# Transformer decoder layer with self-attention, cross-attention, feed-forward block and layer norms

A Trainium2 kernel in raw Bass, and a series of changes to it. Each change is traced through the code, then its result is given.

The eight 128-row blocks of the residual stream live in `xs`, and five instruction streams (`sp`, `pe`, `act`, `pool`, `dve`) carry them through self-attention, cross-attention over eight head groups and a feed-forward block of seven weight pieces. PE multiplies and transposes into eight PSUM banks, ACT and DVE split operands into a rounded part and a remainder, Pool normalises probabilities and computes `rstd`, and SP issues the loads and stores. Softmax state (`prob`, `rmax`, `nbias`, `rsum`, `rinv`) alternates between two slots by unit number. Order between engines comes from counting semaphores, raised by `then_inc` on the producer and awaited through `need`, which skips a wait on an integer of zero or less. `ln_done` starts at `LN0` = 1 from the `csum3` memset and then counts 24 layer norms, eight after each of the three sublayers.

## The inputs

The reference program's inputs, by name, type and shape:

~~~text
x: float32 [8, 128, 512]
ctx_4096: float32 [8, 128, 512]
L0_attn_w_qkv: float32 [512, 768]
L0_attn_w_o: float32 [512, 512]
L0_xattn_Wq: float32 [4096, 512]
L0_xattn_Wk: float32 [1024, 512]
L0_xattn_Wv: float32 [1024, 512]
L0_xattn_Wd: float32 [512, 4096]
L0_ffn_w1: float32 [1792, 512]
L0_ffn_mean_w1: float32 [1792, 512]
L0_ffn_w2: float32 [512, 1792]
L0_ffn_mean_w2: float32 [512, 1792]
L0_ffn_w3: float32 [1792, 512]
L0_ffn_mean_w3: float32 [1792, 512]
~~~

## The kernel

This version passes the check below. Parts that the changes do not touch are left out, as marked.

~~~python
from contextlib import ExitStack
import numpy as np
import concourse.bass as bass
from concourse import mybir
F32 = mybir.dt.float32
F32R = mybir.dt.float32r
ALU = mybir.AluOpType
ACT = mybir.ActivationFunctionType
AXX = mybir.AxisListType.X
P = 128
NB = 8
DM = 512
KT = DM // P
NG = 8
NE = 4
HD = 16
QKV = 768
INTER = 1792
PIECE = 256
NP = INTER // PIECE
NCO = 28
COW = NP * 1024 // NCO
SELF_SCALE = 0.25
CROSS_SCALE = float(P) ** -0.5
NEG = -3.0e38
EPS = 1e-5
C_ID, C_MASK, C_BM, C_COS, C_SIN, C_HALF, C_EPS, C_POW, C_ONE = 0, 128, 256, 264, 280, 296, 298, 299, 300
C_ALL = 428
def need(eng, sem, value):
    if not (isinstance(value, int) and value <= 0):
        eng.wait_ge(sem, value)
def bcast(ap, n, inner):
    if inner:
        a = ap.rearrange("p (a b) -> p a b", b=1)
        return a.to_broadcast([a.shape[0], a.shape[1], n])
    a = ap.rearrange("p (b a) -> p b a", b=1)
    return a.to_broadcast([a.shape[0], n, a.shape[2]])
def decoder_layer(nc, consts_d, x_d, xT_d, ctxT_d, wkv_d, wqkv_d, wo_d, wq_d, wd_d, fw_d, fm_d, out_d):
    with ExitStack() as ctx:
        def sb(name, shape, dt=F32, stack=ctx):
            return stack.enter_context(nc.sbuf_tensor(name, shape, dt))
# ... lines 42 to 50 left out
        ones = consts[:, C_ONE:C_ONE + P]
        xs = sb("xs", [P, NB, DM])
        csum = sb("csum", [P, NCO, 3])
        csum3 = sb("csum3", [P, 4])
        coeff = sb("coeff", [P, 3])
        stats = sb("stats", [P, NB, 6])
        moments = sb("moments", [P, NB, 2])
        varep = sb("varep", [P, NB])
        rstd = sb("rstd", [P, NB])
        rmax = sb("rmax", [P, 2, NE])
        nbias = sb("nbias", [P, 2, NE])
        rsum = sb("rsum", [P, 2, NE])
        rinv = sb("rinv", [P, 2, NE])
        gate_mark = sb("gate_mark", [P, 1])
        prob = sb("prob", [P, 2, NE, P])
        with ExitStack() as r_kv:
            kT = sb("kT", [P, NG, NB * P], F32, r_kv)
            vv = sb("vv", [P, NB, NG * P], F32, r_kv)
            with ExitStack() as r1:
                wk_h = sb("wk_h", [P, KT, 1024], F32R, r1)
                wk_l = sb("wk_l", [P, KT, 1024], F32R, r1)
            with ExitStack() as r1:
                wqkv_h = sb("wqkv_h", [P, KT, QKV], F32R, r1)
# ... lines 74 to 138 left out
        bank = [ctx.enter_context(nc.psum_tensor(f"bank{i}", [P, 512], F32)) for i in range(8)]
        def sem(name):
            return ctx.enter_context(nc.semaphore(name))
# ... lines 142 to 160 left out
        pv_ready, oT_h_ready, oT_l_ready = sem("pv_ready"), sem("oT_h_ready"), sem("oT_l_ready")
        oT_used, oproj_ready, y_done = sem("oT_used"), sem("oproj_ready"), sem("y_done")
        stats_done, moments_done, varep_done = sem("stats_done"), sem("moments_done"), sem("varep_done")
        rstd_ready, ln_done = sem("rstd_ready"), sem("ln_done")
        xnT_turned, xnT_h_ready, xnT_l_ready = sem("xnT_turned"), sem("xnT_h_ready"), sem("xnT_l_ready")
        wq_in, wd_in = [sem(f"wq_in{i}") for i in range(2)], [sem(f"wd_in{i}") for i in range(NE)]
# ... lines 167 to 171 left out
        cross_pv, aT_h_ready, aT_l_ready = sem("cross_pv"), sem("aT_h_ready"), sem("aT_l_ready")
        cross_y, cross_added = sem("cross_y"), sem("cross_added")
        x2T_turned, x2T_h_ready, x2T_l_ready = sem("x2T_turned"), sem("x2T_h_ready"), sem("x2T_l_ready")
        f_in, fd_ready, sign_ready, wf_ready = sem("f_in"), sem("fd_ready"), sem("sign_ready"), sem("wf_ready")
        w13_h_ready, w13_l_ready = sem("w13_h_ready"), sem("w13_l_ready")
        w2_h_ready, w2_l_ready = sem("w2_h_ready"), sem("w2_l_ready")
        gu_ready, silu_done, hf_done = sem("gu_ready"), sem("silu_done"), sem("hf_done")
        hT_h_ready, hT_l_ready = sem("hT_h_ready"), sem("hT_l_ready")
        ffn_ready, ffn_added, out_done = sem("ffn_ready"), sem("ffn_added"), sem("out_done")
        def slot_of(b, g):
            return b * 8 + g
        LN0 = 1
        A_UNITS = NB * NG
        block = ctx.enter_context(nc.Block())
        @block.sync
        def _(sp):
            def co_load(n):
                if n >= 2:
                    need(sp, co_sub, n - 1)
                cols = bass.ts(n % 4, COW)
                sp.dma_start(cw[:, n % 2], fw_d[n // 4][:, :, cols]).then_inc(co_in[n % 2], 16)
                sp.dma_start(cm[:, n % 2], fm_d[n // 4][:, :, cols]).then_inc(co_in[n % 2], 16)
# ... lines 194 to 215 left out
            def wo_load(c):
                if c >= 2:
                    need(sp, wo_ready, c - 1)
                sp.dma_start(wo_r[:, c % 2, :], wo_d[:, c, :]).then_inc(wo_in[c % 2], 16)
            def x_load(b):
                need(sp, x_l_ready, b)
                sp.dma_start(xT_r[:, :, :], xT_d[b]).then_inc(x_in, 16)
            def res_load(b):
                need(sp, y_done, b)
                sp.dma_start(res[:, :], x_d[b]).then_inc(res_in, 16)
            wo_load(0)
# ... lines 227 to 230 left out
            with sp.Fori(2, NB) as b:
                x_load(b)
                res_load(b - 1)
            def wq_load(g, e):
                need(sp, wq_l_ready, 4 * g + e - 1)
                sp.dma_start(wq_r[:, e % 2, :], wq_d[g * NE + e]).then_inc(wq_in[e % 2], 16)
            def wd_load(g, e):
                need(sp, wd_l_ready, 4 * (g - 1) + e + 1)
                sp.dma_start(wd_r[:, e, :], wd_d[g * NE + e]).then_inc(wd_in[e], 16)
            need(sp, qkv_ready, NB)
            wq_load(0, 0)
            wq_load(0, 1)
            for e in range(NE):
                wd_load(0, e)
            res_load(NB - 1)
            wq_load(0, 2)
            wq_load(0, 3)
            with sp.Fori(1, NG) as g:
                wq_load(g, 0)
                wq_load(g, 1)
                for e in range(NE):
                    wd_load(g, e)
                wq_load(g, 2)
                wq_load(g, 3)
            def f_load(p):
                if not (isinstance(p, int) and p == 0):
                    need(sp, wf_ready, 3 * p)
                sp.dma_start(fw[:, :, :], fw_d[p]).then_inc(f_in, 16)
                sp.dma_start(fm[:, :, :], fm_d[p]).then_inc(f_in, 16)
            need(sp, vg_ready, 8 * NG)
            f_load(0)
            with sp.Fori(1, NP) as p:
                f_load(p)
            for b in range(NB):
                need(sp, ln_done, LN0 + 2 * NB + b + 1)
                sp.dma_start(out_d[b], xs[:, b, :]).then_inc(out_done, 16)
            sp.wait_ge(out_done, 16 * NB)
        @block.tensor
        def _(pe):
            def split_product(out, lh, ll, rh, rl, first, last):
                pe.matmul(out, lh, rh, start=first, stop=False)
                pe.matmul(out, lh, rl, start=False, stop=False)
                return pe.matmul(out, ll, rh, start=False, stop=last)
            need(pe, consts_in, 16)
# ... lines 275 to 299 left out
            need(pe, v_copied, 16)
            pe.matmul(bank[7][:, 0:4], ones, csum3[:, 0:4], start=True, stop=True).then_inc(cototal_ready, 1)
            def project_qkv(b):
                need(pe, x_h_ready, b + 1)
# ... lines 304 to 311 left out
            def turn_block(b, j):
# ... lines 313 to 315 left out
                pe.transpose(bank[j % 2][:, 0:P], q_tok[:, bass.ts(j, P)], ident)
                pe.transpose(bank[j % 2][:, P:2 * P], k_rep[:, bass.ts(j, P)], ident).then_inc(blkT_ready, 1)
            def self_scores(b, g):
                s, j = slot_of(b, g), g // 2
# ... lines 320 to 322 left out
                pe.matmul(bank[2 + g % 2][:, :], qT[:, j, :],
                          bd[:, j, bass.ts(g % 2, NE), :], start=True, stop=True).then_inc(scores_ready, 1)
            def turn_probs(s, g):
                need(pe, norm_done, s + 1)
# ... lines 327 to 330 left out
            def self_values(b, q):
                need(pe, pT_copied, 8 * b + 4 * q + 4)
                need(pe, v_two_ready, b + 1)
                need(pe, oT_l_ready, 2 * b + q)
                for j in range(4):
                    mm = pe.matmul(bank[6][32 * j:32 * j + 32, :],
                                   v_two[:, 4 * q + j, :, :].rearrange("p a d -> p (a d)"),
                                   pT[:, j, :], start=True, stop=True)
                mm.then_inc(pv_ready, 1)
            def self_out(b, q):
                need(pe, oT_l_ready, 2 * b + q + 1)
                need(pe, wo_ready, 4 * q + 4)
                if q == 0:
                    need(pe, y_done, b)
                    need(pe, coeff_ready, 1)
                for e in range(NE):
                    pe.matmul(bank[7][:, :], oT_h[:, e, :], wo_s[:, 4 * q + e, :],
                              start=(q == 0 and e == 0), stop=False)
                    mm = pe.matmul(bank[7][:, :], oT_l[:, e, :], wo_s[:, 4 * q + e, :],
                                   start=False, stop=(q == 1 and e == NE - 1))
                mm.then_inc(oT_used, 1)
            def self_iteration(b, first, last):
                for g in range(8):
                    s = slot_of(b, g)
                    if g < 7:
                        self_scores(b, g + 1)
                    elif not last:
                        self_scores(b + 1, 0)
                    if g == 0 and not first:
                        self_values(b - 1, 1)
                    if g == 4:
                        self_values(b, 0)
                    turn_probs(s, g)
                    if g == 1 and not first:
                        self_out(b - 1, 1)
                    if g == 5:
                        self_out(b, 0)
                    if not last:
                        if g == 2:
                            project_qkv(b + 1)
                        if g >= 5:
                            turn_block(b + 1, g - 5)
                        if g == 7:
                            turn_block(b + 1, 3)
# ... lines 375 to 378 left out
                turn_block(0, j)
            self_scores(0, 0)
            self_iteration(0, True, False)
            with pe.Fori(1, NB - 1) as b:
                self_iteration(b, False, False)
            self_iteration(NB - 1, False, True)
            self_values(NB - 1, 1)
            self_out(NB - 1, 1)
            def turn_rows(b, lns, ready):
                need(pe, ln_done, LN0 + lns)
                for k in range(KT):
                    mm = pe.transpose(bank[b][:, bass.ts(k, P)], xs[:, b, bass.ts(k, P)], ident)
                mm.then_inc(ready, 1)
            def q_tile(g, r):
                n, h, e = 8 * g + r, r // 4, r % 4
                need(pe, q_copied, n)
                need(pe, wq_l_ready, 4 * g + e + 1)
                for k in range(KT):
                    tok = bass.ts(h, 512)
                    mm = split_product(bank[0][:, :], wq_h[:, e, k, :], wq_l[:, e, k, :], xnT_h[:, k, tok],
                                       xnT_l[:, k, tok], k == 0, k == KT - 1)
                mm.then_inc(q_ready, 1)
            def cross_scores(g, b):
# ... lines 402 to 404 left out
                for e in range(NE):
                    mm = pe.matmul(bank[1 + b % 2][:, bass.ts(e, P)], qc[:, e, bass.ts(b, P)],
                                   kT[:, g, bass.ts(b, P)], start=(e == 0), stop=(e == NE - 1),
                                   skip_group_check=True)
                mm.then_inc(scores_ready, 1)
# ... lines 410 to 434 left out
            def cross_iteration(g, first, last):
                for b in range(NB):
                    s = 8 * g + b
                    cross_turn(s, b)
                    if b < 7:
                        cross_scores(g, b + 1)
                    elif not last:
                        cross_scores(g + 1, 0)
                    if b > 0:
                        cross_out(g, b - 1)
                    elif not first:
                        cross_out(g - 1, 7)
                    cross_values(s, b)
                    if b < 3:
                        q_tile(g, 5 + b)
                    elif not last:
                        q_tile(g + 1, b - 3)
# ... lines 452 to 493 left out
            def ffn_piece(p, first):
                gate_up(p, 0, 0)
                gate_up(p, 0, 1)
                if not first:
                    ffn_out(p - 1, 1)
                if first:
                    need(pe, x2T_h_ready, 8)
                    need(pe, x2T_l_ready, 8)
                gate_up(p, 1, 0)
                gate_up(p, 1, 1)
                ffn_out(p, 0)
# ... lines 505 to 511 left out
        def _(act):
            def wkv_round(c):
                need(act, wkv_in[c % 2], 16 * (c // 2 + 1))
                dst = wk_h if c < 4 else wv_h
                act.activation(dst[:, c % 4, :], wkv_r[:, c % 2, :], ACT.Copy).then_inc(wkv_h_ready, 1)
# ... lines 517 to 521 left out
            def key_out(h, i):
                need(act, kv_ready, 16 * h + i + 1)
                act.activation(kT[:, i, bass.ts(h, 512)], bank[i][:, :], ACT.Copy).then_inc(k_copied, 1)
            wkv_round(0)
            for j in range(4):
# ... lines 527 to 541 left out
            def x_round(b):
                need(act, x_in, 16 * (b + 1))
                need(act, qkv_ready, b)
                act.activation(xT_h[:, :, :], xT_r[:, :, :], ACT.Copy).then_inc(x_h_ready, 1)
# ... lines 546 to 553 left out
            def block_out(b, j):
                need(act, blkT_ready, 4 * b + j + 1)
                need(act, scores_ready, 8 * (b - 1) + 2 * j + 2)
                act.activation(qT[:, j, :], bank[j % 2][:, 0:P], ACT.Copy).then_inc(qT_ready, 1)
            def exps(s, i, scale):
                need(act, nbias_ready, s + 1)
# ... lines 560 to 574 left out
            def self_iteration(b, first, last):
                for g in range(8):
                    s = slot_of(b, g)
                    if not (last and g == 7):
                        exps(s + 1, (g + 1) % 2, SELF_SCALE)
                    if g == 0 and not first:
                        heads_round(b - 1, 1)
                    if g == 4:
                        heads_round(b, 0)
                    self_turned(b, g)
                    if g == 0 and not last:
                        x_round(b + 1)
                    if not last:
                        if g >= 5:
                            block_out(b + 1, g - 5)
                        if g == 7:
                            block_out(b + 1, 3)
                    if first and g < 4:
                        wo_round(2 * g)
                        wo_round(2 * g + 1)
# ... lines 595 to 604 left out
            def rows_round(b, turned, dst, ready):
                need(act, turned, b + 1)
                act.activation(dst[:, :, bass.ts(b, P)], bank[b][:, :].rearrange("p (k t) -> p k t", k=KT),
                               ACT.Copy).then_inc(ready, 1)
# ... lines 609 to 616 left out
            def q_out(g, r, first):
                n, h, e = 8 * g + r, r // 4, r % 4
                need(act, q_ready, n + 1)
                if not first:
                    need(act, scores_ready, A_UNITS + 8 * (g - 1) + 4 * h + 4)
                act.activation(qc[:, e, bass.ts(h, 512)], bank[0][:, :], ACT.Copy).then_inc(q_copied, 1)
            def probs_round(s, b):
                need(act, pT_ready, A_UNITS + s + 1)
                need(act, cross_pv, s)
                act.activation(pT_h[:, :], bank[3 + b % 2][:, :], ACT.Copy).then_inc(pT_h_ready, 1)
            def attended_round(s, b):
                need(act, cross_pv, s + 1)
                need(act, cross_y, s - 1)
                act.activation(aT_h[:, b % 2, :], bank[5][:, :], ACT.Copy).then_inc(aT_h_ready, 1)
            def cross_iteration(g, first, last):
                for b in range(NB):
                    s = 8 * g + b
                    probs_round(s, b)
                    if not (last and b == 7):
                        exps(A_UNITS + s + 1, (b + 1) % 2, CROSS_SCALE)
                    attended_round(s, b)
                    if b == 0 and not first:
                        for e in range(NE):
                            wd_round(g, e, False)
                    if b < 3:
                        q_out(g, 5 + b, first)
                    elif not last:
                        q_out(g + 1, b - 3, False)
                    if last and 3 <= b <= 5:
                        sign(0, b - 3)
            def sign(p, m):
                n = 3 * p + m
                need(act, fd_ready, n + 1)
                act.activation(fd[:, m % 2, :], fd[:, m % 2, :], ACT.Sign).then_inc(sign_ready, 1)
# ... lines 651 to 676 left out
            def ffn_piece(p, first, last):
                for u in range(4):
                    gate(p, u)
                    hidden_round(p, u, first)
                    if u < 3 and not last:
                        sign(p + 1, u)
# ... lines 683 to 687 left out
        def _(pool):
            def normalise(s, i):
                need(pool, rinv_ready, s + 1)
                pool.tensor_tensor(prob[:, i], prob[:, i], bcast(rinv[:, i, :], P, True), ALU.mult)\
                    .then_inc(norm_done, 1)
            def rope_sums(b):
                need(pool, rope_ready, b + 1)
                need(pool, blkT_ready, 4 * b)
                pool.tensor_tensor(q_tok[:, :], rope1[:, 0:512], rope2[:, 0:512], ALU.add).then_inc(qk_ready, 1)
                k1, k2 = (r[:, 512:640].rearrange("p (g a d) -> p g a d", a=1, d=HD).to_broadcast([P, NG, NE, HD])
                          for r in (rope1, rope2))
                pool.tensor_tensor(k_rep[:, :].rearrange("p (g e d) -> p g e d", g=NG, e=NE), k1, k2, ALU.add)\
                    .then_inc(qk_ready, 1)
            def deviation(n, b, count=1):
                need(pool, varep_done, n + 1)
                pool.tensor_tensor(rstd[:, b:b + count], varep[:, b:b + count],
                                   cpow.to_broadcast([P, count]), ALU.pow).then_inc(rstd_ready, 1)
            def co_subtract(n):
                need(pool, co_in[n % 2], 32 * (n // 2 + 1))
                need(pool, co_sum, n - 1)
                pool.tensor_tensor(cd[:, n % 2], cw[:, n % 2], cm[:, n % 2], ALU.subtract).then_inc(co_sub, 1)
            def self_iteration(b, first, last):
                for g in range(8):
                    normalise(slot_of(b, g), g % 2)
                    if g == 3 and not first:
                        deviation(b - 1, 0)
                    if g == 4 and not last:
                        rope_sums(b + 1)
            need(pool, consts_in, 16)
            for n in range(NCO):
                co_subtract(n)
            need(pool, kv_ready, 32)
            rope_sums(0)
            self_iteration(0, True, False)
            with pool.Fori(1, NB - 1) as b:
                self_iteration(b, False, False)
            self_iteration(NB - 1, False, True)
            def wq_rest(g, e):
                need(pool, wq_h_ready, 4 * g + e + 1)
                pool.tensor_tensor(wq_l[:, e, :, :].rearrange("p k d -> p (k d)"), wq_r[:, e % 2, :],
                                   wq_h[:, e, :, :].rearrange("p k d -> p (k d)").bitcast(F32), ALU.subtract)\
                    .then_inc(wq_l_ready, 1)
            def difference(p, m):
                n = 3 * p + m
                if m == 0:
                    need(pool, f_in, 32 * (p + 1))
                need(pool, wf_ready, n - 1)
                pool.tensor_tensor(fd[:, m % 2, :], fw[:, m, :], fm[:, m, :], ALU.subtract).then_inc(fd_ready, 1)
            def cross_iteration(g, first, last):
                for b in range(NB):
                    s = 8 * g + b
                    if not (last and b == 7):
                        normalise(A_UNITS + s + 1, (b + 1) % 2)
                    if b < NE and not last:
                        wq_rest(g + 1, b)
                    if last and b >= 2:
                        deviation(NB + b - 2, b - 2)
                    if last and 3 <= b <= 5:
                        difference(0, b - 3)
            for e in range(NE):
                wq_rest(0, e)
            deviation(NB - 1, 0)
            normalise(A_UNITS, 0)
            cross_iteration(0, True, False)
            with pool.Fori(1, NG - 1) as g:
                cross_iteration(g, False, False)
            cross_iteration(NG - 1, False, True)
            deviation(2 * NB - 2, NB - 2)
            deviation(2 * NB - 1, NB - 1)
            with pool.Fori(1, NP) as p:
                for m in range(3):
                    difference(p, m)
            for n, b in ((0, 0), (1, 4)):
                deviation(2 * NB + n, b, 4)
        @block.vector
        def _(dve):
            def co_reduce(n):
                need(dve, co_sub, n + 1)
                dve.tensor_reduce(csum[:, n, :], cd[:, n % 2], AXX, ALU.add, apply_absolute_value=True)\
                   .then_inc(co_sum, 1)
            need(dve, consts_in, 16)
            def wkv_rest(c):
                need(dve, wkv_h_ready, c + 1)
                h, l = (wk_h, wk_l) if c < 4 else (wv_h, wv_l)
                dve.tensor_tensor(l[:, c % 4, :], wkv_r[:, c % 2, :], h[:, c % 4, :].bitcast(F32), ALU.subtract)\
                   .then_inc(wkv_l_ready, 1)
            def ctx_rest(h, j):
# ... lines 775 to 778 left out
            def value_out(h, i):
                need(dve, kv_ready, 16 * h + 8 + i + 1)
                dve.tensor_copy(vv[:, 4 * h + i // 2, bass.ts(i % 2, 512)], bank[i][:, :]).then_inc(v_copied, 1)
            wkv_rest(0)
            for j in range(4):
# ... lines 784 to 796 left out
            for k in range(KT):
                need(dve, wqkv_h_ready, k + 1)
                dve.tensor_tensor(wqkv_l[:, k, :], wqkv_r[:, k % 2, :], wqkv_h[:, k, :].bitcast(F32), ALU.subtract)\
                   .then_inc(wqkv_l_ready, 1)
            for i in range(8):
                value_out(1, i)
                co_reduce(19 + i)
            for n in range(27, NCO):
                co_reduce(n)
            need(dve, co_sum, NCO)
            dve.memset(csum3[:, 3:4], 0.0).then_inc(ln_done, LN0)
            dve.tensor_reduce(csum3[:, 0:3], csum[:, :, :].rearrange("p n m -> p m n"), AXX, ALU.add)\
               .then_inc(cototal_ready, 1)
            need(dve, cototal_ready, 2)
            dve.tensor_scalar(coeff[:, :], bank[7][:, 0:3], 1.0 / (INTER * DM), None, ALU.mult)\
               .then_inc(coeff_ready, 1)
            def x_rest(b):
                need(dve, x_h_ready, b + 1)
                dve.tensor_tensor(xT_l[:, :, :], xT_r[:, :, :], xT_h[:, :, :].bitcast(F32), ALU.subtract)\
                   .then_inc(x_l_ready, 1)
            def wo_rest(c):
                need(dve, wo_t_ready, c + 1)
                dve.scalar_tensor_tensor(out=wo_s[:, c, :], in0=wo_r[:, c % 2, :], scalar=half[:, 0:1],
                                         in1=wo_t[:, :], op0=ALU.mult, op1=ALU.add).then_inc(wo_ready, 1)
            def rope(b):
                need(dve, qkv_ready, b + 1)
# ... lines 823 to 829 left out
                    dve.tensor_tensor(r2[:, :, 0:8], src[:, :, 8:16], bcast(rsin[:, 0:8], n, False), ALU.mult)
                    dve.tensor_tensor(r2[:, :, 8:16], src[:, :, 0:8], bcast(rsin[:, 8:16], n, False), ALU.mult)
                dve.tensor_copy(v_tok[:, :], bank[1][:, P:2 * P]).then_inc(rope_ready, 1)
            def values_twice(b):
                need(dve, rope_ready, b + 1)
                need(dve, pv_ready, 2 * b)
                v = v_tok[:, :].rearrange("p (g a d) -> p g a d", a=1, d=HD).to_broadcast([P, NG, 2, HD])
                dve.tensor_copy(v_two[:, :, :, :], v).then_inc(v_two_ready, 1)
            def block_diagonal(b, j):
                need(dve, qT_ready, 4 * b + j + 1)
                need(dve, scores_ready, 8 * (b - 1) + 2 * j + 2)
                dve.tensor_tensor(bd[:, j, :, :], bcast(bank[j % 2][:, P:2 * P], 8, False),
                                  bcast(bmask, P, True), ALU.mult).then_inc(bd_ready, 1)
            def mask_and_max(s, i, score_bank, scale):
                need(dve, scores_ready, s + 1)
                need(dve, pT_ready, s - 1)
                dve.memset(gate_mark[:, :], 0.0)
                for e in range(NE):
                    m = dve.tensor_tensor_reduce(prob[:, i, e, :], score_bank[:, bass.ts(e, P)], cmask, 1.0,
                                                 -3.4e38, ALU.add, ALU.max, rmax[:, i, e:e + 1])
                m.then_inc(masked, 1)
                need(dve, masked, s + 1)
                dve.tensor_scalar(nbias[:, i, :], rmax[:, i, :], -scale, None, ALU.mult).then_inc(nbias_ready, 1)
            def inverse_sums(s, i):
                need(dve, exp_done, s + 1)
                need(dve, norm_done, s - 1)
                dve.reciprocal(rinv[:, i, :], rsum[:, i, :]).then_inc(rinv_ready, 1)
            def heads_rest(b, q):
                need(dve, oT_h_ready, 2 * b + q + 1)
                dve.tensor_tensor(oT_l[:, :, :].rearrange("p e t -> p (e t)"), bank[6][:, :],
                                  oT_h[:, :, :].rearrange("p e t -> p (e t)").bitcast(F32), ALU.subtract)\
                   .then_inc(oT_l_ready, 1)
            def moments_of(n, b, i, rows_ready, count):
                need(dve, rows_ready, count)
                if i == 0:
                    need(dve, ln_done, LN0 + n)
                dve.memset(gate_mark[:, :], 0.0)
                dve.bn_stats(stats[:, i, :], xs[:, b, :]).then_inc(stats_done, 1)
                need(dve, stats_done, n + 1)
                dve.memset(gate_mark[:, :], 0.0)
                dve.bn_aggr(moments[:, i, :], stats[:, i, :]).then_inc(moments_done, 1)
                need(dve, moments_done, n + 1)
                dve.tensor_scalar(varep[:, i:i + 1], moments[:, i, 1:2], EPS, None, ALU.add).then_inc(varep_done, 1)
            def layer_norm(n, b, i):
                need(dve, rstd_ready, n + 1)
                dve.tensor_scalar(xs[:, b, :], xs[:, b, :], moments[:, i, 0:1], rstd[:, i:i + 1], ALU.subtract,
                                  ALU.mult).then_inc(ln_done, 1)
            def self_residual(b):
                need(dve, oT_used, 2 * b + 2)
                need(dve, res_in, 16 * (b + 1))
                dve.tensor_tensor(xs[:, b, :], bank[7][:, :], res[:, :], ALU.add).then_inc(y_done, 1)
            def self_iteration(b, first, last):
                for g in range(8):
                    s = slot_of(b, g)
                    inverse_sums(s, g % 2)
                    if not (last and g == 7):
                        mask_and_max(s + 1, (g + 1) % 2, bank[2 + (g + 1) % 2], SELF_SCALE)
                    if g == 0 and not first:
                        heads_rest(b - 1, 1)
                    if g == 4:
                        heads_rest(b, 0)
                    if not first:
                        if g == 1:
                            values_twice(b)
                        if g == 2:
                            self_residual(b - 1)
                            moments_of(b - 1, b - 1, 0, y_done, b)
                        if g == 4:
                            layer_norm(b - 1, b - 1, 0)
                    if first and g < 4:
                        wo_rest(2 * g)
                        wo_rest(2 * g + 1)
                    if not last:
                        if g == 1:
                            x_rest(b + 1)
                        if g == 3:
                            rope(b + 1)
                        if g >= 5:
                            block_diagonal(b + 1, g - 5)
                        if g == 7:
                            block_diagonal(b + 1, 3)
# ... lines 911 to 913 left out
            for j in range(4):
                block_diagonal(0, j)
            mask_and_max(0, 0, bank[2], SELF_SCALE)
            self_iteration(0, True, False)
            with dve.Fori(1, NB - 1) as b:
                self_iteration(b, False, False)
            self_iteration(NB - 1, False, True)
            heads_rest(NB - 1, 1)
            self_residual(NB - 1)
            moments_of(NB - 1, NB - 1, 0, y_done, NB)
            def rows_rest(b, h_ready, h, l, ready):
                need(dve, h_ready, b + 1)
                tok = bass.ts(b, P)
                dve.tensor_tensor(l[:, :, tok], bank[b][:, :].rearrange("p (k t) -> p k t", k=KT),
                                  h[:, :, tok].bitcast(F32), ALU.subtract).then_inc(ready, 1)
            def wq_round(g, e, first):
                need(dve, wq_in[e % 2], 16 * (2 * g + e // 2 + 1))
                if not first:
                    need(dve, q_ready, 8 * (g - 1) + 4 + e + 1)
                dve.tensor_copy(wq_h[:, e, :, :].rearrange("p k d -> p (k d)"), wq_r[:, e % 2, :])\
                   .then_inc(wq_h_ready, 1)
            def wd_rest(g, e):
                need(dve, wd_h_ready, 4 * g + e + 1)
                dve.tensor_tensor(wd_l[:, e, :], wd_r[:, e, :], wd_h[:, e, :].bitcast(F32), ALU.subtract)\
                   .then_inc(wd_l_ready, 1)
            def values_split(g, b, first):
                s = 8 * g + b
                if not first:
                    need(dve, cross_pv, s - 7)
                src = vv[:, b, bass.ts(g, P)]
                dve.tensor_copy(vg_h[:, b, :], src).then_inc(vg_h_ready, 1)
                need(dve, vg_h_ready, s + 1)
                dve.tensor_tensor(vg_l[:, b, :], src, vg_h[:, b, :].bitcast(F32), ALU.subtract)\
                   .then_inc(vg_ready, 1)
            def probs_rest(s, b):
                need(dve, pT_h_ready, s + 1)
                dve.tensor_tensor(pT_l[:, :], bank[3 + b % 2][:, :], pT_h[:, :].bitcast(F32), ALU.subtract)\
                   .then_inc(pT_l_ready, 1)
            def attended_rest(s, b):
                need(dve, aT_h_ready, s + 1)
                dve.tensor_tensor(aT_l[:, b % 2, :], bank[5][:, :], aT_h[:, b % 2, :].bitcast(F32),
                                  ALU.subtract).then_inc(aT_l_ready, 1)
            def cross_add(g, b):
                s = 8 * g + b
                need(dve, cross_y, s + 1)
                need(dve, ln_done, LN0 + b + 1)
                dve.tensor_tensor(xs[:, b, :], bank[6 + b % 2][:, :], xs[:, b, :], ALU.add)\
                   .then_inc(cross_added, 1)
            def rebuild(p, m):
                n = 3 * p + m
                need(dve, sign_ready, n + 1)
                if m < 2:
                    need(dve, w13_l_ready, 2 * p)
                else:
                    need(dve, w2_l_ready, p)
                dve.scalar_tensor_tensor(out=wf[:, m, :], in0=fd[:, m % 2, :], scalar=coeff[:, m:m + 1],
                                         in1=fm[:, m, :], op0=ALU.mult, op1=ALU.add).then_inc(wf_ready, 1)
            def w13_split(p, c, first):
                need(dve, wf_ready, 3 * p + 2)
                if not first:
                    need(dve, gu_ready, 4 * (p - 1) + 3 + c)
                i = bass.ts(c, P)
                for m in range(2):
                    src = wf[:, m, :].rearrange("p (k i) -> p k i", k=KT)[:, :, i]
# ... lines 978 to 983 left out
            def w2_split(p, first):
                need(dve, wf_ready, 3 * p + 3)
                if not first:
                    need(dve, ffn_ready, 8 * p)
                h, l = (w[:, :, :].rearrange("p c n -> p (c n)") for w in (w2_h, w2_l))
                dve.tensor_copy(h, wf[:, 2, :]).then_inc(w2_h_ready, 1)
                need(dve, w2_h_ready, p + 1)
                dve.tensor_tensor(l, wf[:, 2, :], h.bitcast(F32), ALU.subtract).then_inc(w2_l_ready, 1)
            def cross_iteration(g, first, last):
                for b in range(NB):
                    s = 8 * g + b
                    if not (last and b == 7):
                        mask_and_max(A_UNITS + s + 1, (b + 1) % 2, bank[1 + (b + 1) % 2], CROSS_SCALE)
                    probs_rest(s, b)
                    if b > 0:
                        cross_add(g, b - 1)
                    elif not first:
                        cross_add(g - 1, 7)
                    if not (last and b == 7):
                        inverse_sums(A_UNITS + s + 1, (b + 1) % 2)
                    attended_rest(s, b)
                    if b == 0 and not first:
                        for e in range(NE):
                            wd_rest(g, e)
                    if not last:
                        if b < NE:
                            wq_round(g + 1, b, False)
                        values_split(g + 1, b, False)
                    else:
                        if b >= 1:
                            moments_of(NB + b - 1, b - 1, b - 1, cross_added, s)
                        if b >= 2:
                            layer_norm(NB + b - 2, b - 2, b - 2)
                        if 3 <= b <= 5:
                            rebuild(0, b - 3)
                        if b >= 6:
                            w13_split(0, b - 6, True)
            need(dve, qkv_ready, NB)
            for e in range(NE):
                wq_round(0, e, True)
            for b in range(NB):
                values_split(0, b, True)
            layer_norm(NB - 1, NB - 1, 0)
            for b in range(NB):
                rows_rest(b, xnT_h_ready, xnT_h, xnT_l, xnT_l_ready)
            for e in range(NE):
                wd_rest(0, e)
            mask_and_max(A_UNITS, 0, bank[1], CROSS_SCALE)
            inverse_sums(A_UNITS, 0)
            cross_iteration(0, True, False)
            with dve.Fori(1, NG - 1) as g:
                cross_iteration(g, False, False)
            cross_iteration(NG - 1, False, True)
            layer_norm(2 * NB - 2, NB - 2, NB - 2)
            cross_add(NG - 1, 7)
            moments_of(2 * NB - 1, NB - 1, NB - 1, cross_added, 64)
            layer_norm(2 * NB - 1, NB - 1, NB - 1)
            w2_split(0, True)
            for b in range(NB):
                rows_rest(b, x2T_h_ready, x2T_h, x2T_l, x2T_l_ready)
            def hidden(p, u):
                need(dve, silu_done, 4 * p + u + 1)
                need(dve, hT_l_ready, 4 * p + u - 1)
                dve.tensor_tensor(hf[:, u % 2, :], bank[2 + u % 2][:, :], silu[:, u % 2, :], ALU.mult)\
                   .then_inc(hf_done, 1)
            def hidden_rest(p, u):
                need(dve, hT_h_ready, 4 * p + u + 1)
                dve.tensor_tensor(hT_l[:, u // 2, u % 2, :], hf[:, u % 2, :],
                                  hT_h[:, u // 2, u % 2, :].bitcast(F32), ALU.subtract).then_inc(hT_l_ready, 1)
            def ffn_add(p, h, t):
                n, b = 8 * p + 4 * h + t, 4 * h + t
                need(dve, ffn_ready, n + 1)
                need(dve, ln_done, LN0 + 2 * NB)
                dve.tensor_tensor(xs[:, b, :], bank[4 + t][:, :], xs[:, b, :], ALU.add).then_inc(ffn_added, 1)
            def ffn_piece(p, first, last):
                for u in range(4):
                    hidden(p, u)
                    hidden_rest(p, u)
                    if u == 1 and not first:
                        for t in range(4):
                            ffn_add(p - 1, 1, t)
                        w2_split(p, False)
                    if not last:
                        if u < 3:
                            rebuild(p + 1, u)
                        if u >= 2:
                            w13_split(p + 1, u - 2, False)
                for t in range(4):
                    ffn_add(p, 0, t)
# ... lines 1073 to 1076 left out
            for h in range(2):
                n = 2 * NB + 4 * h
                for t in range(4):
# ... lines 1080 to 1082 left out
                    need(dve, ffn_added, 8 * NP - 8 + b + 1)
                    dve.bn_stats(stats[:, b, :], xs[:, b, :]).then_inc(stats_done, 1)
                for t in range(4):
                    need(dve, stats_done, n + t + 1)
                    dve.bn_aggr(moments[:, 4 * h + t, :], stats[:, 4 * h + t, :]).then_inc(moments_done, 1)
                need(dve, moments_done, n + 4)
                dve.tensor_scalar(varep[:, 4 * h:4 * h + 4], moments[:, 4 * h:4 * h + 4, 1], EPS, None, ALU.add)\
                   .then_inc(varep_done, 1)
                need(dve, rstd_ready, 2 * NB + h + 1)
                for b in range(4 * h, 4 * h + 4):
                    dve.tensor_scalar(xs[:, b, :], xs[:, b, :], moments[:, b, 0:1], rstd[:, b:b + 1],
                                      ALU.subtract, ALU.mult).then_inc(ln_done, 1)
def constants():
    c = np.zeros((P, C_ALL), np.float32)
# ... lines 1097 to 1112 left out
def kernel(x, ctx_4096, L0_attn_w_qkv, L0_attn_w_o, L0_xattn_Wq, L0_xattn_Wk, L0_xattn_Wv, L0_xattn_Wd,
# ... lines 1114 to 1116 left out
    def arr(a):
        return np.asarray(a)
# ... lines 1119 to 1122 left out
    def w13(w):
        return arr(w).reshape(NP, PIECE, KT, P).transpose(0, 3, 2, 1).reshape(NP, P, 1024)
    def w2(w):
        return arr(w).T.reshape(NP, 2, P, DM).transpose(0, 2, 1, 3).reshape(NP, P, 1024)
# ... lines 1127 to 1143 left out
    args = [nc.dram_tensor(n, a.shape, mybir.dt.from_np(a.dtype), kind="ExternalInput").ap()
            for n, a in arrays.items()]
    out = nc.dram_tensor("out", (NB, P, DM), F32, kind="ExternalOutput").ap()
# ... lines 1147 to 1150 left out
~~~

## The check

Each version is built for the chip and then run in the instruction-level simulator with its race detector on. The run must end, and the outputs must be finite and agree with the reference within bounds. A version can fail by a data race (a PSUM bank conflict among them), a semaphore race, a deadlock, NaN or inf, wrong values, a read of memory that it has not written, or a refusal by the build. The simulator fills memory that was never written with NaN and refuses most reads of bytes that still belong to an earlier tile.

## Change 1, to the kernel above

~~~diff
--- before.py
+++ after.py
@@ -180,7 +180,6 @@
         ffn_ready, ffn_added, out_done = sem("ffn_ready"), sem("ffn_added"), sem("out_done")
         def slot_of(b, g):
             return b * 8 + g
-        LN0 = 1
         A_UNITS = NB * NG
         block = ctx.enter_context(nc.Block())
         @block.sync
@@ -262,7 +261,7 @@
             with sp.Fori(1, NP) as p:
                 f_load(p)
             for b in range(NB):
-                need(sp, ln_done, LN0 + 2 * NB + b + 1)
+                need(sp, ln_done, 2 * NB + b + 1)
                 sp.dma_start(out_d[b], xs[:, b, :]).then_inc(out_done, 16)
             sp.wait_ge(out_done, 16 * NB)
         @block.tensor
@@ -385,7 +384,7 @@
             self_values(NB - 1, 1)
             self_out(NB - 1, 1)
             def turn_rows(b, lns, ready):
-                need(pe, ln_done, LN0 + lns)
+                need(pe, ln_done, lns)
                 for k in range(KT):
                     mm = pe.transpose(bank[b][:, bass.ts(k, P)], xs[:, b, bass.ts(k, P)], ident)
                 mm.then_inc(ready, 1)
@@ -804,7 +803,7 @@
             for n in range(27, NCO):
                 co_reduce(n)
             need(dve, co_sum, NCO)
-            dve.memset(csum3[:, 3:4], 0.0).then_inc(ln_done, LN0)
+            dve.memset(csum3[:, 3:4], 0.0)
             dve.tensor_reduce(csum3[:, 0:3], csum[:, :, :].rearrange("p n m -> p m n"), AXX, ALU.add)\
                .then_inc(cototal_ready, 1)
             need(dve, cototal_ready, 2)
@@ -843,7 +842,6 @@
             def mask_and_max(s, i, score_bank, scale):
                 need(dve, scores_ready, s + 1)
                 need(dve, pT_ready, s - 1)
-                dve.memset(gate_mark[:, :], 0.0)
                 for e in range(NE):
                     m = dve.tensor_tensor_reduce(prob[:, i, e, :], score_bank[:, bass.ts(e, P)], cmask, 1.0,
                                                  -3.4e38, ALU.add, ALU.max, rmax[:, i, e:e + 1])
@@ -862,7 +860,7 @@
             def moments_of(n, b, i, rows_ready, count):
                 need(dve, rows_ready, count)
                 if i == 0:
-                    need(dve, ln_done, LN0 + n)
+                    need(dve, ln_done, n)
                 dve.memset(gate_mark[:, :], 0.0)
                 dve.bn_stats(stats[:, i, :], xs[:, b, :]).then_inc(stats_done, 1)
                 need(dve, stats_done, n + 1)
@@ -956,7 +954,7 @@
             def cross_add(g, b):
                 s = 8 * g + b
                 need(dve, cross_y, s + 1)
-                need(dve, ln_done, LN0 + b + 1)
+                need(dve, ln_done, b + 1)
                 dve.tensor_tensor(xs[:, b, :], bank[6 + b % 2][:, :], xs[:, b, :], ALU.add)\
                    .then_inc(cross_added, 1)
             def rebuild(p, m):
@@ -1053,7 +1051,7 @@
             def ffn_add(p, h, t):
                 n, b = 8 * p + 4 * h + t, 4 * h + t
                 need(dve, ffn_ready, n + 1)
-                need(dve, ln_done, LN0 + 2 * NB)
+                need(dve, ln_done, 2 * NB)
                 dve.tensor_tensor(xs[:, b, :], bank[4 + t][:, :], xs[:, b, :], ALU.add).then_inc(ffn_added, 1)
             def ffn_piece(p, first, last):
                 for u in range(4):
~~~

The change drops the `LN0` offset, so that `ln_done` counts only layer norm completions, and removes the `gate_mark` memset from `mask_and_max`. Two things are to be checked: whether every wait on `ln_done` still names the count reached by the layer norm it depends on, and whether the waits left in `mask_and_max` order its writes of `prob`, `rmax` and `nbias` after all earlier readers.

With `LN0` at 1, `ln_done` stood at 1 + k after k layer norms. The `csum3` memset now adds nothing, so it stands at k, and each printed wait has lost the same 1: `turn_rows` waits for `lns`, `cross_add` for `b + 1`, `ffn_add` for 16, the stores for 17 to 24. `moments_of` waits for `n`, and at n = 0 no layer norm precedes it. Each wait names the same layer norm. The memset stays ahead of the `tensor_reduce` that raises `cototal_ready` on DVE's strict FIFO queue.

Unit s uses slot s % 2, last held by unit s - 2. `exps` starts after `nbias_ready`, `inverse_sums` after `exp_done`, `normalise` after `rinv_ready`, and `turn_probs` after `norm_done`. `need(dve, pT_ready, s - 1)` therefore closes this chain for unit s - 2: `prob` is transposed, `exps` has read `nbias`, and `rmax` was read by the `tensor_scalar` that raised `nbias_ready`. The deleted memset wrote a buffer outside the chain.

Verdict: it passes the check.

Result: the version passed the check.

## Change 2, on top of change 1

~~~diff
--- before.py
+++ after.py
@@ -61,7 +61,6 @@
         nbias = sb("nbias", [P, 2, NE])
         rsum = sb("rsum", [P, 2, NE])
         rinv = sb("rinv", [P, 2, NE])
-        gate_mark = sb("gate_mark", [P, 1])
         prob = sb("prob", [P, 2, NE, P])
         with ExitStack() as r_kv:
             kT = sb("kT", [P, NG, NB * P], F32, r_kv)
@@ -241,9 +240,9 @@
             wq_load(0, 1)
             for e in range(NE):
                 wd_load(0, e)
-            res_load(NB - 1)
             wq_load(0, 2)
             wq_load(0, 3)
+            res_load(NB - 1)
             with sp.Fori(1, NG) as g:
                 wq_load(g, 0)
                 wq_load(g, 1)
@@ -745,7 +744,7 @@
                         difference(0, b - 3)
             for e in range(NE):
                 wq_rest(0, e)
-            deviation(NB - 1, 0)
+            deviation(NB - 1, NB - 1)
             normalise(A_UNITS, 0)
             cross_iteration(0, True, False)
             with pool.Fori(1, NG - 1) as g:
@@ -835,7 +834,7 @@
                 v = v_tok[:, :].rearrange("p (g a d) -> p g a d", a=1, d=HD).to_broadcast([P, NG, 2, HD])
                 dve.tensor_copy(v_two[:, :, :, :], v).then_inc(v_two_ready, 1)
             def block_diagonal(b, j):
-                need(dve, qT_ready, 4 * b + j + 1)
+                need(dve, blkT_ready, 4 * b + j + 1)
                 need(dve, scores_ready, 8 * (b - 1) + 2 * j + 2)
                 dve.tensor_tensor(bd[:, j, :, :], bcast(bank[j % 2][:, P:2 * P], 8, False),
                                   bcast(bmask, P, True), ALU.mult).then_inc(bd_ready, 1)
@@ -857,20 +856,17 @@
                 dve.tensor_tensor(oT_l[:, :, :].rearrange("p e t -> p (e t)"), bank[6][:, :],
                                   oT_h[:, :, :].rearrange("p e t -> p (e t)").bitcast(F32), ALU.subtract)\
                    .then_inc(oT_l_ready, 1)
-            def moments_of(n, b, i, rows_ready, count):
+            def moments_of(n, b, rows_ready, count):
                 need(dve, rows_ready, count)
-                if i == 0:
-                    need(dve, ln_done, n)
-                dve.memset(gate_mark[:, :], 0.0)
-                dve.bn_stats(stats[:, i, :], xs[:, b, :]).then_inc(stats_done, 1)
+                need(dve, ln_done, n)
+                dve.bn_stats(stats[:, b, :], xs[:, b, :]).then_inc(stats_done, 1)
                 need(dve, stats_done, n + 1)
-                dve.memset(gate_mark[:, :], 0.0)
-                dve.bn_aggr(moments[:, i, :], stats[:, i, :]).then_inc(moments_done, 1)
+                dve.bn_aggr(moments[:, b, :], stats[:, b, :]).then_inc(moments_done, 1)
                 need(dve, moments_done, n + 1)
-                dve.tensor_scalar(varep[:, i:i + 1], moments[:, i, 1:2], EPS, None, ALU.add).then_inc(varep_done, 1)
-            def layer_norm(n, b, i):
+                dve.tensor_scalar(varep[:, bass.ds(b, 1)], moments[:, b, 1:2], EPS, None, ALU.add).then_inc(varep_done, 1)
+            def layer_norm(n, b):
                 need(dve, rstd_ready, n + 1)
-                dve.tensor_scalar(xs[:, b, :], xs[:, b, :], moments[:, i, 0:1], rstd[:, i:i + 1], ALU.subtract,
+                dve.tensor_scalar(xs[:, b, :], xs[:, b, :], moments[:, b, 0:1], rstd[:, bass.ds(b, 1)], ALU.subtract,
                                   ALU.mult).then_inc(ln_done, 1)
             def self_residual(b):
                 need(dve, oT_used, 2 * b + 2)
@@ -891,9 +887,9 @@
                             values_twice(b)
                         if g == 2:
                             self_residual(b - 1)
-                            moments_of(b - 1, b - 1, 0, y_done, b)
+                            moments_of(b - 1, b - 1, y_done, b)
                         if g == 4:
-                            layer_norm(b - 1, b - 1, 0)
+                            layer_norm(b - 1, b - 1)
                     if first and g < 4:
                         wo_rest(2 * g)
                         wo_rest(2 * g + 1)
@@ -918,7 +914,7 @@
             self_iteration(NB - 1, False, True)
             heads_rest(NB - 1, 1)
             self_residual(NB - 1)
-            moments_of(NB - 1, NB - 1, 0, y_done, NB)
+            moments_of(NB - 1, NB - 1, y_done, NB)
             def rows_rest(b, h_ready, h, l, ready):
                 need(dve, h_ready, b + 1)
                 tok = bass.ts(b, P)
@@ -1009,9 +1005,9 @@
                         values_split(g + 1, b, False)
                     else:
                         if b >= 1:
-                            moments_of(NB + b - 1, b - 1, b - 1, cross_added, s)
+                            moments_of(NB + b - 1, b - 1, cross_added, s)
                         if b >= 2:
-                            layer_norm(NB + b - 2, b - 2, b - 2)
+                            layer_norm(NB + b - 2, b - 2)
                         if 3 <= b <= 5:
                             rebuild(0, b - 3)
                         if b >= 6:
@@ -1021,7 +1017,7 @@
                 wq_round(0, e, True)
             for b in range(NB):
                 values_split(0, b, True)
-            layer_norm(NB - 1, NB - 1, 0)
+            layer_norm(NB - 1, NB - 1)
             for b in range(NB):
                 rows_rest(b, xnT_h_ready, xnT_h, xnT_l, xnT_l_ready)
             for e in range(NE):
@@ -1032,10 +1028,10 @@
             with dve.Fori(1, NG - 1) as g:
                 cross_iteration(g, False, False)
             cross_iteration(NG - 1, False, True)
-            layer_norm(2 * NB - 2, NB - 2, NB - 2)
+            layer_norm(2 * NB - 2, NB - 2)
             cross_add(NG - 1, 7)
-            moments_of(2 * NB - 1, NB - 1, NB - 1, cross_added, 64)
-            layer_norm(2 * NB - 1, NB - 1, NB - 1)
+            moments_of(2 * NB - 1, NB - 1, cross_added, 64)
+            layer_norm(2 * NB - 1, NB - 1)
             w2_split(0, True)
             for b in range(NB):
                 rows_rest(b, x2T_h_ready, x2T_h, x2T_l, x2T_l_ready)
@@ -1052,6 +1048,7 @@
                 n, b = 8 * p + 4 * h + t, 4 * h + t
                 need(dve, ffn_ready, n + 1)
                 need(dve, ln_done, 2 * NB)
+                need(dve, ffn_added, n - 7)
                 dve.tensor_tensor(xs[:, b, :], bank[4 + t][:, :], xs[:, b, :], ALU.add).then_inc(ffn_added, 1)
             def ffn_piece(p, first, last):
                 for u in range(4):
~~~

The change removes `gate_mark`, indexes the normalisation statistics by block, moves `res_load(NB - 1)`, and alters waits in `block_diagonal`, `moments_of` and `ffn_add`. Two things are to be checked: whether `deviation` handles the same `varep` and `rstd` column as `moments_of` and `layer_norm` for every block, and whether the wait in `wq_load(0, 2)` can be met before `res_load(NB - 1)` is issued.

Pool's `self_iteration` still calls `deviation(b - 1, 0)`, while `moments_of` and `layer_norm` use column b - 1. They agree for blocks 0 and 7; for blocks 1 to 6 `layer_norm` reads an `rstd` column not yet written, first in iteration 2.

`wq_load(0, 2)` waits for `wq_l_ready` 1, hence for `wq_round(0, 0, True)`. DVE reaches that only past `self_residual(NB - 1)`, which waits for `res_in` 128, and the eighth load now stands behind `wq_load(0, 2)`. That circle closes only after iteration 7.

`block_diagonal(0, 0)` runs before the first iteration. It reads `bank[0][:, P:2 * P]` after `blkT_ready` 1; ACT's `block_out` reads `bank[0][:, 0:P]` after the same count. Both `scores_ready` values are -6, which `need` skips, and DVE no longer waits for `qT_ready`, raised by ACT's copy. Two engines read one bank on all 128 partitions unordered. The Trainium skill's "PSUM — Partial Sum Buffer" page counts read against read there as a collision, so this fault is met first.

Verdict: it fails with a data race.

Result: the version failed with a data race.

~~~text
PsumBankConflict: PSUM bank conflict (core 0): Activation READ(bank0) and the earlier DVE READ(bank0) both use PSUM bank 0, partitions 0-31, and nothing orders them: the earlier instruction is DVE instruction #77 and engine Activation is only synchronized with DVE instructions through #75. Two engines may not access one 2048-byte PSUM bank within the same 32-partition quadrant at the same time, reads included and whether or not their bytes overlap (here partitions 0-127 on DVE and 0-127 on Activation): the bank is one single-ported RAM per partition and the hardware does not arbitrate. On trn2 the NEFF runs to completion and NRT reports TRAINIUM_NC_ERROR_TYPE_PSUM_COLLISION (NRT_EXEC_COMPLETED_WITH_ERR, code 1004), a colliding read can return corrupted data and a colliding Activation or DVE write is mostly dropped; measured for every pairing of a PE write, an Activation read or write and a DVE read or write in one block, clean across quadrants and across banks. Order the two with a semaphore wait, or put them on different banks. (neuron-cc's scheduler fences such pairs, in a pass concourse does not run; Tile serializes the accesses to each PSUM bank.)
[cut]
~~~

## Change 3, to the kernel above

~~~diff
--- before.py
+++ after.py
@@ -956,7 +956,7 @@
             def cross_add(g, b):
                 s = 8 * g + b
                 need(dve, cross_y, s + 1)
-                need(dve, ln_done, LN0 + b + 1)
+                need(dve, ln_done, b + 1)
                 dve.tensor_tensor(xs[:, b, :], bank[6 + b % 2][:, :], xs[:, b, :], ALU.add)\
                    .then_inc(cross_added, 1)
             def rebuild(p, m):
~~~

The change makes `cross_add` wait for `ln_done` to reach `b + 1` instead of `LN0 + b + 1`, while the initial increment by `LN0` stays. Two things are to be checked: whether the `layer_norm` write of `xs[:, b, :]` is complete before `cross_add` reads it, and whether the transposes in `turn_rows` have finished reading `xs[:, b, :]` before `cross_add` overwrites it.

`ln_done` is 1 after the `csum3` memset and 1 + k after k layer norms, so `b + 1` alone covers layer norms 0 to b - 1. `cross_add` stands on the DVE queue behind `layer_norm(NB - 1, NB - 1, 0)` and behind the eight `rows_rest` calls on `xnT`. The last of these waits for `xnT_h_ready` 8. `rows_round` raises that count after `need(act, turned, b + 1)`, and PE raises `turned` in `turn_rows`, which for block 7 has to wait for `LN0 + lns` = 9, the count after the eighth layer norm. Nine is 1 + 8, so all eight layer norms have completed before DVE passes `rows_rest`, and the lowered wait is already met.

Each `turn_rows` puts `.then_inc(ready, 1)` on its fourth transpose, and PE's MATMULs complete in program order. A count of 8 therefore means that all 32 transposes have read `xs`. DVE has waited for what follows that count before the first `cross_add`, so every `cross_add` overwrite of `xs[:, b, :]` comes after those reads.

Verdict: it passes the check.

Result: the version passed the check.
